# A change to a kernel

A Trainium2 kernel in raw Bass. Each change is traced through the code before it is run; then its result is given, and at the end why.

## The inputs

From the reference program:

~~~python
kernel_name = 'mk_macaron_d2_jaxref_r4_e44e8f'
~~~

The reference program's inputs, by name, type and shape:

~~~text
L0_attn_x: float32 [2, 2048, 256]
L0_attn_Wq: float32 [256, 256]
L0_attn_Wk: float32 [256, 256]
L0_attn_Wv: float32 [256, 256]
L0_attn_Wff: float32 [256, 256]
L0_attn_bff: float32 [256]
L0_ffn_gate_w: float32 [6, 256]
L0_ffn_gate_b: float32 [6]
L0_ffn_ew1: float32 [6, 256, 256]
L0_ffn_ew2: float32 [6, 256, 256]
L0_ffn_ew3: float32 [6, 256, 256]
L0_ffn_fc1: float32 [256, 256]
L0_ffn_fc2: float32 [256, 256]
L0_ffn_fc3: float32 [256, 256]
L1_attn_w_q: float32 [256, 256]
L1_attn_w_k: float32 [256, 256]
L1_attn_w_v: float32 [256, 256]
L1_attn_w_o: float32 [256, 256]
L1_attn_rel_emb: float32 [65, 16]
L1_ffn_wf: float32 [256, 256]
L1_ffn_uf: float32 [256, 256]
L1_ffn_bf: float32 [256]
L1_ffn_wi: float32 [256, 256]
L1_ffn_ui: float32 [256, 256]
L1_ffn_bi: float32 [256]
L1_ffn_wc: float32 [256, 256]
L1_ffn_uc: float32 [256, 256]
L1_ffn_bc: float32 [256]
L1_ffn_wo: float32 [256, 256]
L1_ffn_uo: float32 [256, 256]
L1_ffn_bo: float32 [256]
L1_ffn_in_c: float32 [256]
~~~

## The kernel

This version passes the check below. Parts that the changes do not touch are left out, as marked.

~~~python
from contextlib import ExitStack
import numpy as np
import concourse.bass as bass
from concourse import mybir
ALU = mybir.AluOpType
ACT = mybir.ActivationFunctionType
F32 = mybir.dt.float32
BF16 = mybir.dt.bfloat16
F32R = mybir.dt.float32r
AX_X = mybir.AxisListType.X
P = 128
D = 256
# ... lines 13 to 36 left out
        after = [n + 1 for n in nums if n + 1 not in nums]
# ... lines 38 to 45 left out
def alloc(nc, ctx, io):
    k = Core(nc, io)
    def sb(name, shape, dt=F32):
        return ctx.enter_context(nc.sbuf_tensor(name, shape, dt))
# ... lines 50 to 53 left out
    k.ident = sb("ident_sb", [P, P])
    k.neghalf = sb("neghalf", [P, TB])
    k.psum = ctx.enter_context(nc.psum_tensor("psum", [P, 8, BLK], F32))
# ... lines 57 to 59 left out
    def sb(name, shape):
        return ctx.enter_context(k.nc.sbuf_tensor(f"{name}{n}", shape, F32))
# ... lines 62 to 64 left out
class LayerNorm:
# ... lines 66 to 105 left out
    def pe_transpose(self, half, c, bank):
        k, nc = self.k, self.k.nc
        for t in range(TB):
            last = nc.tensor.transpose(k.psum[:, bank, t * P:(t + 1) * P],
                                       k.xn[:, half, t, c * P:(c + 1) * P], k.ident[:, :])
# ... lines 111 to 131 left out
def load_stage(k, ctx):
    nc, io = k.nc, k.io
    s_in = k.semaphore("s_in")
    with nc.Block() as block:
        @block.sync
        def _(sp):
# ... lines 138 to 141 left out
            sp.dma_start(k.ident[:, :], io["ident"][:, :]).then_inc(s_in, 16)
# ... lines 143 to 146 left out
def moe_stage(k, ctx, run):
    nc, io = k.nc, k.io
    sem = lambda name: k.semaphore(f"moe{run}_{name}")
    with ExitStack() as local:
        def sb(name, shape, dt=F32):
            return local.enter_context(nc.sbuf_tensor(f"moe{run}_{name}", shape, dt))
# ... lines 153 to 196 left out
        with nc.Block() as block:
# ... lines 198 to 223 left out
            def _(pe):
# ... lines 225 to 237 left out
                def gate_transpose(n, half):
                    pe.wait_ge(t_free, n * 4 + 3 + CREDIT)
                    for t in range(TB):
                        last = nc.tensor.transpose(k.psum[:, 7, t * P:(t + 1) * P],
                                                   pT[:, half, t * P:(t + 1) * P], k.ident[:, :])
# ... lines 243 to 426 left out
REL = 32
BAND = REL + P
SKEW = BAND + 1
# ... lines 430 to 437 left out
def dram(k, name, shape, dt=F32):
    return k.nc.dram_tensor(name, shape, dt, kind="Internal").ap()
# ... lines 440 to 451 left out
def fill_bias_tiles(k, sp):
    n = NH // FILLS
    for i in range(FILLS):
        tiles = k.BB[0:NH * KT * P * SKEW].rearrange("(t x) -> t x", x=P * SKEW)
        dst = tiles[i * n * KT:(i + 1) * n * KT, 0:P * BAND]
        src = k.io["bias0"][0:1, :].to_broadcast([n * KT, P * BAND])
        sp.dma_start(dst, src).then_inc(k.filled, 16)
def qkv_causal_stage(k, ctx, V):
    nc, io = k.nc, k.io
    sem = lambda name: k.semaphore(f"qkvc_{name}")
    with ExitStack() as local:
        def sb(name, shape, dt=F32):
            return local.enter_context(nc.sbuf_tensor(f"qkvc_{name}", shape, dt))
# ... lines 465 to 497 left out
        with nc.Block() as block:
# ... lines 499 to 551 left out
            def _(pe):
# ... lines 553 to 579 left out
                def rel_scores(n, pair, left):
# ... lines 581 to 585 left out
                    for t2 in range(2):
                        t = 2 * pair + t2
                        for e in range(2):
                            for wp, xp in PRODUCTS:
                                for side in range(2):
                                    rows = slice(64 * side, 64 * side + 64)
                                    last = nc.tensor.matmul(k.psum[:, 4 + 2 * pair + side, t2 * HW:(t2 + 1) * HW],
# ... lines 593 to 612 left out
            def _(act):
# ... lines 614 to 626 left out
                def rel_scores(n, half, pair):
# ... lines 628 to 630 left out
                    for side in range(2):
                        src = k.psum[:, 4 + 2 * pair + side, :].rearrange("p (t h j) -> p h t j", t=2, h=HC)
                        last = nc.scalar.copy(tsb[:, half, side * HC:(side + 1) * HC, 2 * pair:2 * pair + 2, :], src)
# ... lines 634 to 719 left out
        def sb(name, shape, dt=F32):
            return local.enter_context(nc.sbuf_tensor(f"qkvf_{name}", shape, dt))
# ... lines 722 to 871 left out
def heads_full_stage(k, ctx, V):
    nc, io = k.nc, k.io
    sem = lambda name: k.semaphore(f"full_{name}")
    with ExitStack() as local:
        def sb(name, shape, dt=F32):
            return local.enter_context(nc.sbuf_tensor(f"full_{name}", shape, dt))
# ... lines 878 to 910 left out
        def slot(q, p):
            return 2 * ((q * SEG + p) % 2)
# ... lines 913 to 920 left out
        with nc.Block() as block:
# ... lines 922 to 977 left out
            def _(pe):
# ... lines 979 to 992 left out
                def weighted(i, q, kt):
# ... lines 994 to 997 left out
                    for j in range(NQ):
                        last = nc.tensor.matmul(k.psum[32 * j:32 * j + VP, 7, :], vh[:, q % 2, kt, :],
                                                pT[:, kt % 4, j * BLK:(j + 1) * BLK],
                                                start=(kt == 0), stop=(kt == KT - 1), skip_group_check=True)
                    last.then_inc(pv_done, 1)
                def far(i, q, p):
# ... lines 1004 to 1012 left out
                    t, b = u // 2, slot(q, p)
# ... lines 1014 to 1019 left out
                def row(i, q):
                    pe.wait_ge(mm_ready, i + 1)
                    pe.wait_ge(m_free, 2 + i * NF + NF)
                    nc.tensor.matmul(k.psum[0:KT, slot((q + 1) % 4, ROW_AT), 0:P], mm[:, q % 2, :], negI[:, :],
# ... lines 1024 to 1053 left out
            def _(act):
# ... lines 1055 to 1065 left out
                def row(i, q):
                    act.wait_ge(row_ready, i + 1)
                    nc.scalar.copy(rows[:, q % 2, :], k.psum[0:KT, slot((q + 1) % 4, ROW_AT), 0:P]).then_inc(row_done, 1)
# ... lines 1069 to 1086 left out
            def _(dve):
                dve.sem_inc(pv_done, PVC)
                dve.sem_inc(m_free, 2)
                for q in (0, 1):
                    nc.vector.memset(k_sb[:, q, :].bitcast(F32), 1.0).then_inc(ones, 1)
                nc.vector.memset(vh[:, :, :, DH + 1:VP], 0.0)
                nc.vector.memset(vh[:, :, :, DH:DH + 1], 1.0).then_inc(const, 1)
                nc.vector.tensor_scalar(negI[:, :], k.ident[:, :], -1.0, None, ALU.mult).then_inc(const, 2)
                def far(i, q, p):
                    u = far_of(p)
                    dve.wait_ge(m_ready, i * NF + u + 1)
                    b = slot(q, p)
                    src = k.psum[:, b:b + 2, :].rearrange("p b n -> p (b n)")
                    nc.vector.reduce_max(mx[:, q % 2, u // 2, u % 2:u % 2 + 1], src, AX_X).then_inc(m_free, 1)
                def top(i, q, first=False):
                    dve.wait_ge(m_free, 2 + (i + 1) * NF)
                    if not first:
                        dve.wait_ge(row_done, i)
                    nc.vector.reduce_max(mm[:, q % 2, :], mx[:, q % 2, :, :], AX_X).then_inc(mm_ready, 1)
                for p in range(SEG):
                    if p != ROW_AT:
                        far(0, 0, p)
                for p in range(AHEAD):
                    if p == 1:
                        top(0, 0, True)
                    if p != ROW_AT:
                        far(1, 1, p)
                def body(i, q, left):
                    for ahead, h, p in segment(q, left):
                        if p == 1 and ahead == 2:
                            top(i + 1, (q + 1) % 4)
                        far(i + ahead, h, p)
                    if left == 1:
                        top(i + 1, (q + 1) % 4)
                full_heads_loop(dve, body)
NSTEP = KT // 2
LEAD = 12
def strip_units(kt):
    return [(kt, max(kt, lo), lo + TB) for lo in range(0, KT, TB) if lo + TB > kt]
def unit_bias(unit):
    kt, lo, hi = unit
    return [(t, t == kt) for t in (kt, kt + 1) if lo <= t < hi]
def step_units(n):
    both = strip_units(n) + strip_units(KT - 1 - n)
    return [u for u in both if unit_bias(u)] + [u for u in both if not unit_bias(u)]
def step_maxima(n):
    small, large = n, KT - 1 - n
    far = lambda t: max(t * P - REL, 0)
    first = min(far(large), WIDE)
    rest = [(large, first, far(large), 1)] if far(large) > first else []
    rest += [(small, 0, far(small), 0)] if far(small) else []
    rest.sort(key=lambda x: x[1] - x[2])
    at, second = 0, []
    for t, lo, hi, entry in rest:
        second.append((t, lo, hi, at, entry))
        at = BLK if hi - lo <= BLK else hi - lo
    return [("far", [(large, 0, first, 0, 0)]), ("far", second), ("band", (small, large))]
def bank_runs(pieces):
    out = []
    for t, lo, hi, off, _ in pieces:
        while lo < hi:
            end = min(hi, lo + BLK - off % BLK)
            out.append((t, lo, end, off // BLK, off % BLK))
            off, lo = off + end - lo, end
    return out
def heads_causal_stage(k, ctx, V):
    nc, io = k.nc, k.io
    sem = lambda name: k.semaphore(f"causal_{name}")
    with ExitStack() as local:
        def sb(name, shape, dt=F32):
            return local.enter_context(nc.sbuf_tensor(f"causal_{name}", shape, dt))
        q_sb = sb("q", [P, 4, S], F32R)
        k_sb = sb("k", [P, 4, S], F32R)
        bt = sb("bias", [P, 4, KT, BAND])
        pT = sb("probs", [P, 2, KT + 1, P])
        vh = sb("vh", [P, 2, KT, VP])
        osb = sb("out", [P, 2, BLK])
        mx = sb("tops", [P, 2, KT, 3])
        top = sb("top", [P, 2, KT])
        turn = sb("turn", [P, 2, NSTEP])
# ... lines 1167 to 1172 stand in the diff
        NS = NSTEP * NU
        NF = 3 * NSTEP
        SEG = NF + 1
        LOADS = 8
        PVC = 4 * NSTEP
        PC = NS
        UNITS = [step_units(n) for n in range(NSTEP)]
        MAXIMA = [u for n in range(NSTEP) for u in step_maxima(n)]
        assert all(len(u) == NU for u in UNITS)
        qk_loaded = [sem(f"qk_loaded{q}") for q in range(4)]
        bt_loaded = [sem(f"bt_loaded{q}") for q in range(4)]
        skewed = sem("skewed")
        row_loaded = [sem(f"row_loaded{q}") for q in range(4)]
        ones = sem("ones")
        const = sem("const")
        s_ready = sem("s_ready")
        p_ready = sem("p_ready")
        pv_done = sem("pv_done")
        m_ready = sem("m_ready")
        m_free = sem("m_free")
        top_ready = sem("top_ready")
        mm_ready = sem("mm_ready")
        row_ready = sem("row_ready")
        row_done = sem("row_done")
        vh_ready = sem("vh_ready")
        o_free = sem("o_free")
        o_stored = [sem(f"o_stored{r}") for r in range(2)]
        mm_stored = [sem(f"mm_stored{r}") for r in range(2)]
        band_stored = [sem(f"band_stored{n}") for n in range(NSTEP)]
        def bank(q, u):
            return 4 + (q + u) % FULL_BANKS
        def slot(q, p):
            return 2 * ((q * SEG + p) % 2)
        def far_of(p):
            return p if p < ROW_AT else p - 1
        def place(n, t, kt):
            return t + 1 if kt == n else t - kt
        def band_tile(n, i):
            o = 2 * n + i
            return head[:, o, :] if o < KT - 4 else tail[:, o - (KT - 4), :]
        def band_pair(n):
            o = 2 * n
            return head[:, o:o + 2, :] if o < KT - 4 else tail[:, o - (KT - 4):o - (KT - 4) + 2, :]
        def segment(q, left):
            out = [(1, (q + 1) % 4, p) for p in range(LEAD, SEG)] if left else []
            if left > 1:
                out += [(2, (q + 2) % 4, p) for p in range(LEAD) if p != ROW_AT]
            return out
        SIDE = (0, 1, 1, 0, 1)
        ROW_STEP = (SEG - LEAD + ROW_AT + 2) // 3 - 1
        with nc.Block() as block:
            @block.sync
            def _(sp):
                def skew(i):
                    rows = k.BB[1:1 + NH * KT * P * SKEW].rearrange("(h t p c) -> h t p c", h=NH, t=KT, p=P)
                    dst = rows[bass.ds(i, 1), :, :, 0:REL].rearrange("a t p j -> p (a t) j")
                    src = k.TD[bass.ds(i, 1), :, :, :].rearrange("a p t j -> p (a t) j")
                    sp.dma_start(dst, src).then_inc(skewed, 16)
                def load(i, q, ahead=True):
                    sp.wait_ge(pv_done, i * NSTEP + NSTEP)
                    head_rows = lambda part, x: k.QC[x][part, :, bass.ds(i, 1), :, :]
                    for base in (0, TILE_ROWS):
                        sp.dma_start(q_sb[base:base + 2 * DH, q, :].bitcast(F32), head_rows(slice(0, 2), 0)).then_inc(qk_loaded[q], 16)
                        sp.dma_start(q_sb[base + 2 * DH:base + 3 * DH, q, :].bitcast(F32), head_rows(0, 0)).then_inc(qk_loaded[q], 16)
                        sp.dma_start(k_sb[base:base + DH, q, :].bitcast(F32), head_rows(0, 1)).then_inc(qk_loaded[q], 16)
                        sp.dma_start(k_sb[base + DH:base + 3 * DH, q, :].bitcast(F32), head_rows(slice(0, 2), 1)).then_inc(qk_loaded[q], 16)
                    sp.wait_ge(skewed, 16 * (i + 1))
                    tiles = k.BB[0:NH * KT * P * SKEW].rearrange("(t x) -> t x", x=P * SKEW)
                    src = tiles[bass.ds(i * KT, KT), 0:P * BAND]
                    sp.dma_start(bt[:, q, :, :], src.rearrange("t (r c) -> r t c", c=BAND)).then_inc(bt_loaded[q], 16)
                    if ahead:
                        skew(i + 1)
                def row_load(i, q):
                    sp.wait_ge(row_done, 1 + i + 1)
                    for base in (0, TILE_ROWS):
                        at = base + PARTS_ROWS
                        dst = q_sb[at:at + 1, q, :].bitcast(F32)
                        sp.dma_start(dst, rows[:, q % 2, :].bitcast(F32)).then_inc(row_loaded[q], 16)
                    sp.dma_start(k.MD[bass.ds(i, 1), :, :].rearrange("a p t -> (a p) t"),
                                 mm[:, q % 2, :].bitcast(F32)).then_inc(mm_stored[q % 2], 16)
# ... lines 1253 to 1291 left out
            def _(pool):
# ... lines 1293 to 1299 left out
                def store_band(i, n):
                    pool.wait_ge(m_free, 2 + i * NF + 3 * n + 3)
                    dst = k.PB[bass.DynSlice(i * KT + n, 2, KT - 1 - 2 * n), 0:P * BAND].rearrange("t (r c) -> r t c", c=BAND)
# ... lines 1303 to 1313 left out
                    for ahead, h, p in segment(q, left):
                        if far_of(p) % 3 == 2:
                            store_band(i + ahead, far_of(p) // 3)
                full_heads_loop(pool, body)
                for n in range(NSTEP):
                    pool.wait_ge(band_stored[n], 16 * NH)
            @block.tensor
            def _(pe):
                def score(i, q, n, x):
                    u = n * NU + x
                    kt, lo, hi = UNITS[n][x]
                    b = bank(q, u)
                    if u >= FULL_BANKS:
                        pe.wait_ge(p_ready, PC + i * NS + u + 1 - FULL_BANKS)
                    else:
                        former = max(v for v in range(NS) if bank((q + 3) % 4, v) == b)
                        pe.wait_ge(p_ready, PC - NS + i * NS + former + 1)
                    if u == 0:
                        pe.wait_ge(row_loaded[q], 32 * (i // 4 + 1 + q // 3))
                    base = TILE_ROWS * SIDE[x]
                    at = slice(base, base + PARTS_ROWS + 1)
                    biased = len(unit_bias(UNITS[n][x])) > 0
                    last = nc.tensor.matmul(k.psum[:, b, 0:(hi - lo) * P], k_sb[at, q, kt * P:(kt + 1) * P],
                                            q_sb[at, q, lo * P:hi * P], start=True, stop=not biased, skip_group_check=True)
                    if not biased:
                        last.then_inc(s_ready, 1)
                def bias(q, n, x):
                    kt, lo, hi = UNITS[n][x]
                    b = bank(q, n * NU + x)
                    for t, diagonal in unit_bias(UNITS[n][x]):
                        at = (t - lo) * P
                        if diagonal:
                            last = nc.tensor.matmul(k.psum[:, b, at:at + P], bt[:, q, t, REL:BAND], k.ident[:, :],
                                                    start=False, stop=True, skip_group_check=True)
                        else:
                            last = nc.tensor.matmul(k.psum[P - REL:P, b, at:at + REL], bt[:, q, t, 0:REL],
                                                    k.ident[:, 0:REL], start=False, stop=True, skip_group_check=True)
                    if unit_bias(UNITS[n][x]):
                        last.then_inc(s_ready, 1)
                def weighted(i, q, n):
                    pe.wait_ge(p_ready, PC + i * NS + (n + 1) * NU)
                    if n == 0:
                        pe.wait_ge(vh_ready, i + 1)
                        pe.wait_ge(o_free, i + 1)
                    for kt in (n, KT - 1 - n):
                        for j in range(QB):
                            tiles = range(kt + (j - kt) % QB, KT, QB)
                            if not tiles:
                                continue
                            first = place(n, tiles[0], kt)
                            last = nc.tensor.matmul(k.psum[32 * j:32 * j + VP, 7, tiles[0] // QB * P:BLK], vh[:, q % 2, kt, :],
                                                    pT[:, n % 2, first:first + QB * (len(tiles) - 1) + 1:QB, :],
                                                    start=(kt == 0), stop=(kt == KT // 2), skip_group_check=True)
                    last.then_inc(pv_done, 1)
                def far(i, q, p):
                    u = far_of(p)
                    if u == 0:
                        pe.wait_ge(qk_loaded[q], 16 * LOADS * (i // 4 + 1))
                    if p - 2 == ROW_AT:
                        pe.wait_ge(row_done, i + 1)
                    elif p >= 2:
                        pe.wait_ge(m_free, 2 + i * NF + far_of(p - 2) + 1)
                    else:
                        pe.wait_ge(m_free, 2 + (i - 1) * NF + far_of(SEG + p - 2) + 1)
                    b = slot(q, p)
                    kind, pieces = MAXIMA[u]
                    if kind == "far":
                        runs = bank_runs(pieces)
                        for t, lo, hi, side, at0 in (runs if u % 3 else runs[::-1]):
                            at = slice(TILE_ROWS * side, TILE_ROWS * side + PARTS_ROWS)
                            last = nc.tensor.matmul(k.psum[:, b + side, at0:at0 + hi - lo], q_sb[at, q, t * P:(t + 1) * P],
                                                    k_sb[at, q, lo:hi], start=True, stop=True)
                    else:
                        for side, t in ((1, pieces[1]), (0, pieces[0])):
                            c0 = 0 if t else REL
                            at = slice(TILE_ROWS * side, TILE_ROWS * side + PARTS_ROWS)
                            last = nc.tensor.matmul(k.psum[:, b + side, c0:BAND], q_sb[at, q, t * P:(t + 1) * P],
                                                    k_sb[at, q, t * P - REL + c0:(t + 1) * P], start=True, stop=True)
                    last.then_inc(m_ready, 1)
                def row(i, q):
# ... lines 1394 to 1399 stand in the diff
                    score(i, q, n, 0)
                pe.wait_ge(const, 3)
                for p in range(SEG):
                    if p != ROW_AT:
                        far(0, 0, p)
                for p in range(LEAD):
                    if p != ROW_AT:
                        far(1, 1, p)
                    else:
                        row(0, 0)
                open_step(0, 0, 0)
                bias(0, 0, 0)
                for x in (1, 2):
                    score(0, 0, 0, x)
                    bias(0, 0, x)
                def body(i, q, left):
                    ring = segment(q, left)
                    for n in range(NSTEP):
                        maxima = ring[3 * n:3 * n + 3]
                        score(i, q, n, 3)
                        score(i, q, n, 4)
                        after = (i, q, n + 1) if n + 1 < NSTEP else (i + 1, (q + 1) % 4, 0)
                        more = n + 1 < NSTEP or left
                        if more:
# ... lines 1424 to 1429 stand in the diff
                            bias(*after[1:], 1)
                            score(*after, 2)
                        for ahead, h, p in maxima[2:]:
                            far(i + ahead, h, p)
                        if more:
                            bias(*after[1:], 2)
                        weighted(i, q, n)
                        if left and n == ROW_STEP:
                            row(i + 1, (q + 1) % 4)
                full_heads_loop(pe, body)
            @block.scalar
            def _(act):
                act.sem_inc(p_ready, PC)
                act.sem_inc(o_free, 1)
                act.sem_inc(row_done, 1)
                def exps(i, q, n, units):
                    if units[0] == 0:
                        act.wait_ge(pv_done, PVC + i * NSTEP + n - 1)
                    for x in units:
                        u = n * NU + x
                        kt, lo, hi = UNITS[n][x]
                        first = place(n, lo, kt)
                        act.wait_ge(s_ready, i * NS + u + 1)
                        dst = pT[:, n % 2, first:first + hi - lo, :].rearrange("p t c -> p (t c)")
                        nc.scalar.activation(dst, k.psum[:, bank(q, u), 0:(hi - lo) * P], ACT.Exp).then_inc(p_ready, 1)
                def row(i, q):
                    act.wait_ge(row_ready, i + 1)
                    nc.scalar.copy(rows[:, q % 2, :], k.psum[0:KT, slot((q + 1) % 4, ROW_AT), 0:P]).then_inc(row_done, 1)
                def out(i, r):
                    act.wait_ge(pv_done, PVC + (i + 1) * NSTEP)
                    act.wait_ge(o_stored[r], 16 * (1 + 2 * QB * (i // 2)))
                    nc.scalar.copy(osb[:, r, :], k.psum[:, 7, :]).then_inc(o_free, 1)
                row(0, 0)
                exps(0, 0, 0, (0, 1, 2))
                def body(i, q, left):
                    for n in range(NSTEP):
                        exps(i, q, n, (3, 4))
                        if left and n == ROW_STEP + 1:
                            act.wait_ge(row_loaded[(q + 3) % 4], 32 * ((i + 3) // 4 + (q + 3) % 4 // 3))
                            row(i + 1, (q + 1) % 4)
                        if n + 1 < NSTEP:
                            exps(i, q, n + 1, (0, 1, 2))
                    if left:
                        exps(i + 1, (q + 1) % 4, 0, (0, 1, 2))
                    out(i, q % 2)
                full_heads_loop(act, body)
            @block.vector
            def _(dve):
                dve.sem_inc(pv_done, PVC)
                dve.sem_inc(m_free, 2)
                for q in (0, 1):
                    nc.vector.memset(k_sb[:, q, :].bitcast(F32), 1.0).then_inc(ones, 1)
                nc.vector.memset(vh[:, :, :, DH + 1:VP], 0.0)
# ... lines 1483 to 1488 stand in the diff
                    r, b = q % 2, slot(q, p)
                    kind, pieces = MAXIMA[u]
                    dve.wait_ge(m_ready, i * NF + u + 1)
                    if kind == "far":
                        both = k.psum[:, b:b + 2, :].rearrange("p b n -> p (b n)")
                        for t, lo, hi, off, entry in pieces:
                            last = nc.vector.reduce_max(mx[:, r, t, entry:entry + 1], both[:, off:off + hi - lo], AX_X)
                    else:
                        n = u // 3
                        if n == 0:
                            dve.wait_ge(bt_loaded[q], 16 * (i // 4 + 1))
                        if not first:
                            dve.wait_ge(band_stored[n], 16 * i)
                        nc.vector.memset(turn[:, r, n:n + 1], 0.0)
                        for side, t in enumerate(pieces):
                            c0 = 0 if t else REL
                            last = nc.vector.tensor_tensor_reduce(band_tile(n, side)[:, c0:BAND], k.psum[:, b + side, c0:BAND],
                                                                  bt[:, q, t, c0:BAND], 1.0, -3e38, ALU.add, ALU.max,
                                                                  mx[:, r, t, 2:3])
                    last.then_inc(m_free, 1)
                def tops(i, q, first=False):
                    r = q % 2
                    dve.wait_ge(m_free, 2 + (i + 1) * NF)
                    nc.vector.reduce_max(top[:, r, :], mx[:, r, :, :], AX_X).then_inc(top_ready, 1)
                    dve.wait_ge(top_ready, i + 1)
                    if not first:
                        dve.wait_ge(row_done, i)
                    dve.wait_ge(mm_stored[r], 16 * (i // 2 + 1))
                    nc.vector.tensor_copy(mm[:, r, :], top[:, r, :]).then_inc(mm_ready, 1)
                dve.wait_ge(const, 3)
                for p in range(SEG):
                    if p != ROW_AT:
                        far(0, 0, p, True)
                for p in range(LEAD):
                    if p == 1:
                        tops(0, 0, True)
                    if p != ROW_AT:
                        far(1, 1, p)
                def body(i, q, left):
                    for ahead, h, p in segment(q, left):
                        if p == 1 and ahead == 2:
                            tops(i + 1, (q + 1) % 4)
                        far(i + ahead, h, p)
                    if left == 1:
                        tops(i + 1, (q + 1) % 4)
                full_heads_loop(dve, body)
def alloc_big(k, ctx):
    n = k.scratch = k.scratch + 1
    k.big = ctx.enter_context(k.nc.sbuf_tensor(f"big{n}", [P, 19 * 1024], F32))
def full_attention(k, ctx):
    alloc_full_attention(k, ctx)
    with ExitStack() as local:
        V = local.enter_context(k.nc.sbuf_tensor("full_values", [P, NB, H, KT, DH], F32))
        qkv_full_stage(k, ctx, V)
        k.free_semaphores()
        heads_full_stage(k, ctx, V)
        k.free_semaphores()
    with ExitStack() as local:
        alloc_big(k, local)
        project_full_stage(k, ctx)
def project_full_stage(k, ctx):
    nc, io = k.nc, k.io
    sem = lambda name: k.semaphore(f"proj0_{name}")
    big = k.big
    at = [0]
    def take(n):
        at[0] += n
        return big[:, at[0] - n:at[0]]
    w = take(C * D).rearrange("p (c f) -> p c f", c=C)
    num = take(2 * C * BLK).rearrange("p (r c n) -> p r c n", r=2, c=C)
    rd = take(2 * C * BLK).rearrange("p (r c n) -> p r c n", r=2, c=C)
    o = take(2 * C * BLK).rearrange("p (r c n) -> p r c n", r=2, c=C)
    rec = take(BLK)
    bias = take(D)
    spread = take(P)
    s_w, s_rec, s_rc = sem("weights"), sem("recip_dma"), sem("recip")
    s_ld = [sem(f"loaded{r}") for r in range(2)]
    rb_ready = sem("rb_ready")
    o_ready = sem("o_ready")
    y_ready = sem("y_ready")
# ... lines 1569 to 1636 left out
def project_causal_stage(k, ctx):
    nc, io = k.nc, k.io
    sem = lambda name: k.semaphore(f"proj1_{name}")
    with ExitStack() as local:
        def sb(name, shape, dt=F32):
            return local.enter_context(nc.sbuf_tensor(f"proj1_{name}", shape, dt))
# ... lines 1643 to 1667 left out
        with nc.Block() as block:
# ... lines 1669 to 1706 left out
            def _(pe):
                pe.sem_inc(tp_ready, 2 * TB)
                pe.wait_ge(s_w, 16 * W_DMAS)
                def transposes(n, half):
                    for t in range(TB):
                        pe.wait_ge(exp_done, n * TB + t + 1)
                        pe.wait_ge(tp_free, n * TB + t + 1)
                        for g in range(GROUP):
                            last = nc.tensor.transpose(k.psum[:, 6 + t % 2, g * P:(g + 1) * P],
                                                       wt[:, half, t, g * P:(g + 1) * P], k.ident[:, :])
# ... lines 1717 to 2040 left out
def _tables():
# ... lines 2042 to 2047 left out
    r, c = np.arange(P)[:, None], np.arange(BAND)[None, :]
    mask = np.where(c - REL > r, f(NEG), f(0)).astype(f).reshape(1, P * BAND)
# ... lines 2050 to 2057 left out
def kernel(**inputs):
# ... lines 2059 to 2083 left out
    arrays["ident"] = _np.eye(P, dtype=_np.float32)
# ... lines 2085 to 2095 left out
~~~

## The check

Each version is built for the chip and then run in the instruction-level simulator with its race detector on. The run must end, and the outputs must be finite and agree with the reference within bounds. A version can fail by a data race, a semaphore race, a deadlock, NaN or inf, wrong values, a read of memory that it has not written, or a refusal by the build. The simulator fills memory that was never written with NaN and refuses most reads of bytes that still belong to an earlier tile. The race detector takes semaphore waits and drains, with what follows from them, as order. Queue order serves between TensorE's matmuls and transposes, except in the row-tile case below; on another engine it does not order a compute instruction's write after an earlier compute instruction's read, whatever the distance. It also counts as data races, when nothing orders them, two engines on one PSUM bank and 32-partition quadrant, reads included; two matmuls from different row tiles of one tiling mode into one bank and quadrant; and two Pool instructions in which different Q7 cores both read or both write the same 16 partitions, the cores being counted from each operand's start partition. A wait on an engine's compute instruction covers its earlier compute instructions. Most reads of SBUF or PSUM bytes last written under another tensor's name are refused, padding included.

## Change 1, to the kernel above

~~~diff
--- before.py
+++ after.py
@@ -1167,6 +1167,7 @@
         mm = sb("top_short", [P, 2, KT], F32R)
         rows = sb("rows", [KT, 2, P], F32R)
         negI = sb("negident", [P, P])
+        zeros = sb("zeros", [P, P], BF16)
         tail = sb("band_tail", [P, 4, BAND])
         head = k.xn[:, :, :, :].rearrange("p a b c -> p (a b c)")[:, 0:(KT - 4) * BAND].rearrange("p (t c) -> p t c", c=BAND)
         NU = 5
@@ -1394,6 +1395,10 @@
                     pe.wait_ge(mm_ready, i + 1)
                     nc.tensor.matmul(k.psum[0:KT, slot((q + 1) % 4, ROW_AT), 0:P], mm[:, q % 2, :].bitcast(F32), negI[:, :],
                                      start=True, stop=True).then_inc(row_ready, 1)
+                def keep_warm():
+                    for side in range(2):
+                        nc.tensor.matmul(k.psum[:, 7, 2 * side * P:2 * (side + 1) * P], zeros[:, :], k.ident[:, :].bitcast(BF16),
+                                         start=False, stop=False, skip_group_check=True)
                 def open_step(i, q, n):
                     if n == 0:
                         pe.wait_ge(bt_loaded[q], 16 * (i // 4 + 1))
@@ -1424,6 +1429,8 @@
                             open_step(*after)
                         for ahead, h, p in maxima[:2]:
                             far(i + ahead, h, p)
+                        if n > 0:
+                            keep_warm()
                         if more:
                             bias(*after[1:], 0)
                             score(*after, 1)
@@ -1483,6 +1490,7 @@
                 nc.vector.memset(vh[:, :, :, DH:DH + 1], 1.0).then_inc(const, 1)
                 nc.vector.memset(band_tile(0, 0)[:, 0:REL], NEG)
                 nc.vector.memset(mx[:, :, :, :], -3e38)
+                nc.vector.memset(zeros[:, :], 0.0)
                 nc.vector.tensor_scalar(negI[:, :], k.ident[:, :], -1.0, None, ALU.mult).then_inc(const, 2)
                 def far(i, q, p, first=False):
                     u = far_of(p)
~~~

### Trace

1. The diff by hunk.
   - Hunk 1 adds the SBUF tensor `zeros`, [P, P] BF16, 256 bytes per partition.
   - Hunk 2 defines `keep_warm`: two matmuls into PSUM bank 7, columns 0:256 and 256:512, all 128 partitions, with `start=False, stop=False` and no semaphore.
   - Hunk 3 calls it on the PE in `body` for `n > 0`, after `far` on `maxima[:2]` and before `bias(*after[1:], 0)`, outside `if more:`.
   - Hunk 4 adds a VectorE memset of `zeros` before the `negI` write.

2. Are the operands legal? `zeros` is stationary: K = 128, M = 128, bf16. `k.ident[:, :].bitcast(BF16)` turns 128 fp32 columns into 256 bf16 columns. The output slice `2 * side * P:2 * (side + 1) * P` is 256 wide for side 0 and for side 1, so it matches. Both inputs are bf16, the output is fp32, and each output takes 1 KiB of one 2 KiB bank.

3. Who writes `zeros` before the PE reads it? DVE issues `memset(zeros)`, then `tensor_scalar(negI...)` with `then_inc(const, 2)`. The `vh` memset gives 1, so the PE's `wait_ge(const, 3)` can pass only after the `negI` instruction. A wait on that instruction covers the earlier memset. All 128 columns are written under this name. `ident` comes from `load_stage`, and this stage's diagonal bias and `negI` already read it.

4. Can the product be other than zero? An fp32 1.0 is 0x3F800000, whose halves are bf16 0.0 and 1.0; an fp32 0.0 gives two zeros. Zero times finite values is zero, so no NaN arises from the operands.

5. Does adding zero preserve bank 7? In `weighted` at n = 0, kt = 0 comes first with `start=True`. `tiles` for column group j is `range(j % QB, KT, QB)`, and `tiles[0] // QB` is 0, so columns 0:BLK are written in the quadrant at 32j. By the Trainium skill's page on PSUM, the bits are then set for every column of those quadrants, and a later matmul without `first_mm` adds. The printed `32 * j` placement and `QB` groups cover the bank's quadrants. `VP` and `QB` are defined in left-out lines; `out` already copies all of `k.psum[:, 7, :]`, which needs finite values in every row.

6. Run one head by hand. At n = 0 `keep_warm` is skipped and `weighted(i, q, 0)` opens the bank. At n = 1 `keep_warm` adds zero, then `weighted(i, q, 1)` adds its parts with `start=False`, as kt is 1 and KT-2. A middle trip is the same. At the last trip, n = NSTEP-1, `keep_warm` precedes kt = NSTEP-1 and kt = KT//2, the latter carrying `stop`. No call falls between that stop and the next head's start. The zero region is not cleared, since neither new matmul has `start`.

7. Could it hit ACT's read of bank 7? `out(i, r)` waits for `pv_done >= PVC + (i + 1) * NSTEP`, met only by the last `weighted` of head i. The last `keep_warm` of head i precedes that matmul, and the same page states that matmuls complete in program order. For head i+1 the first call is at n = 1, after `weighted(i + 1, q, 0)` waited on `o_free >= i + 2`. `o_free` starts at 1 and gains 1 per `out`, so i+2 means `out(i)` finished. The bank and quadrant are therefore free of ACT.

8. Other PE writers of bank 7: `far` and `row` use `slot`, banks 0 to 3. `score` uses `4 + (q + u) % FULL_BANKS`; that constant is left out, but the kernel holds bank 7 for accumulation across a head. Is there a row-tile clash? `weighted` contracts over `vh[:, ...]`, 128 partitions, and `keep_warm` also uses 128, so both use the full row span. The 64-row tiles of `score` and `far` land in other banks.

9. Semaphores and waits: no increment is added, and no wait is moved or removed. The new calls hold the PE for bounded time only, so no cycle can form. `s_ready`, `m_ready` and `pv_done` keep their counts.

10. Space grows by 256 bytes per partition; the total cannot be formed from the printed lines. The memset is a plain bf16 SBUF write with no overlap with `negI` or `mx`.

11. Weighing: no fault was found. The riskiest access is the whole-bank write to bank 7 during the open accumulation. `if n > 0` together with `pe.wait_ge(o_free, i + 1)` at n = 0 closes it, since the kt = 0 start has set every column's bit. The forecast is that the version passes; what remains open is the unseen constants and the SBUF total.

Verdict before the run: it passes the check (chance of passing: 90 in 100).

### Result

The version passed the check. It also gave the right result on a Trainium2 chip.

## Why change 1 passed

A near version failed with a data race:

~~~text
PsumBankConflict: PSUM bank conflict (core 0): DVE READ(psum) and the earlier PE WRITE(psum) both use PSUM bank 2, partitions 0-31, and nothing orders them: the earlier instruction is PE instruction #13607 and engine DVE is only synchronized with PE instructions through #13604.
Prior Instruction I-19386 :  PE Matmult out=[dt.float32@psum_set+1184:[[4096, 128], [1, 256]]] in=[dt.bfloat16@ident_sb_set:[[256, 128], [1, 256]], dt.bfloat16@ident_sb_set:[[256, 128], [1, 128]]] start_tensor_calc=True stop_tensor_calc=True tile_size=(128, 128) tile_position=(0, 0) 
[cut]
~~~

From that version to this one:

~~~diff
--- before.py
+++ after.py
@@ -1168,4 +1168,5 @@
         rows = sb("rows", [KT, 2, P], F32R)
         negI = sb("negident", [P, P])
+        zeros = sb("zeros", [P, P], BF16)
         tail = sb("band_tail", [P, 4, BAND])
         head = k.xn[:, :, :, :].rearrange("p a b c -> p (a b c)")[:, 0:(KT - 4) * BAND].rearrange("p (t c) -> p t c", c=BAND)
@@ -1395,9 +1396,8 @@
                     nc.tensor.matmul(k.psum[0:KT, slot((q + 1) % 4, ROW_AT), 0:P], mm[:, q % 2, :].bitcast(F32), negI[:, :],
                                      start=True, stop=True).then_inc(row_ready, 1)
-                def keep_warm(q, p):
-                    spare = k.ident[:, :].bitcast(BF16)
+                def keep_warm():
                     for side in range(2):
-                        nc.tensor.matmul(k.psum[:, slot(q, p) + side, BAND:BAND + 2 * P], spare[:, 0:P], spare,
-                                         start=True, stop=True)
+                        nc.tensor.matmul(k.psum[:, 7, 2 * side * P:2 * (side + 1) * P], zeros[:, :], k.ident[:, :].bitcast(BF16),
+                                         start=False, stop=False, skip_group_check=True)
                 def open_step(i, q, n):
                     if n == 0:
@@ -1430,6 +1430,6 @@
                         for ahead, h, p in maxima[:2]:
                             far(i + ahead, h, p)
-                        if maxima:
-                            keep_warm(*maxima[0][1:])
+                        if n > 0:
+                            keep_warm()
                         if more:
                             bias(*after[1:], 0)
@@ -1491,4 +1491,5 @@
                 nc.vector.memset(band_tile(0, 0)[:, 0:REL], NEG)
                 nc.vector.memset(mx[:, :, :, :], -3e38)
+                nc.vector.memset(zeros[:, :], 0.0)
                 nc.vector.tensor_scalar(negI[:, :], k.ident[:, :], -1.0, None, ALU.mult).then_inc(const, 2)
                 def far(i, q, p, first=False):
~~~

The easiest break is bank 7, which ScalarE reads in `out`. At n = 0 a filler matmul would come before `weighted(i, q, 0)`, the call holding `pe.wait_ge(o_free, i + 1)`; `if n > 0` excludes it. From n = 1 the previous head's copy is finished, and the last filler of a head precedes the `weighted` whose `pv_done` releases `out`. The kt = 0 matmuls have set the bits over all columns. By the Trainium skill's page on PSUM, a matmul without `first_mm` then adds, here zero from the memset `zeros`.

The near version wrote to `slot(q, p) + side` from column BAND of `maxima[0]`, after its `far` had issued `last.then_inc(m_ready, 1)`. The message's +1184 is 2 × 512 + 160: bank 2, column 160, which is BAND. VectorE was synchronized only through #13604, while the filler was #13607, so the VectorE read of that bank was unordered with it; the reader is likely `far` on VectorE. Different columns do not help, because the deciding rule is per bank and 32-partition quadrant, reads included. The check and the PSUM page both state it. In bank 7 the later `weighted` increment covers the filler.

The trace in hindsight. The forecast was right. Step 7 decided it: `out(i)` brings `o_free` to i + 2, which `weighted(i + 1, q, 0)` awaits, and the first filler of that head comes later. Steps 5 and 6 close the accumulation. Step 5 rested on the left-out `QB` and `VP`, and step 8 on the left-out `FULL_BANKS` and `TILE_ROWS`; step 10 left the space total open. The pass settles that it fits and that the simulator meets no bank clash or unwritten read; the separate chip run gave the right result there.

To carry over. When filler matmuls are added to a PSUM bank that another engine reads, check that a later signalled matmul covers them before that read, and that the wait for the previous read stands ahead of the first one. Into an open accumulation they must add zero without `start`.
